# A change to a kernel

A Trainium2 kernel in Tile for eight cores. Each change is traced through the code before it is run; then its result is given, and at the end why.

## The reference

~~~python
import numpy as np
import jax
import jax.numpy as jnp
def _softmax(x, axis=-1):
    return jax.nn.softmax(x, axis=axis)
def _gelu(x):
    return jax.nn.gelu(x, approximate=True)
def _silu(x):
    return jax.nn.silu(x)
def _sigmoid(x):
    return jax.nn.sigmoid(x)
def _layernorm(x, axis=-1, eps=1e-05):
    m = jnp.mean(x, axis=axis, keepdims=True)
    v = jnp.var(x, axis=axis, keepdims=True)
    return (x - m) / jnp.sqrt(v + eps)
def _scatter_add(tgt, idx, src, axis=0):
    return tgt.at[idx].add(src)
def _segment_sum(src, seg, n):
    return jax.ops.segment_sum(src, seg, n)
kernel_name = 'mk_xattn_seq_d1_seqx_r2_879c67'
def setup_float32(seed: int=0):
    np.random.seed(seed)
    _w = jnp.asarray
    def _rec_inputs():
        import jax
        import jax.numpy as jnp
        _rk = jax.random.key(0)
        x = 7.22e-05 + 1 * jax.random.normal(jax.random.fold_in(_rk, 1), (32, 256, 1024), jnp.float32)
        _lenS = 256 - jax.random.randint(jax.random.fold_in(_rk, 7), (32,), 0, max(1, 256 // 4) + 1, jnp.int32)
        _lenS2 = 256 - jax.random.randint(jax.random.fold_in(_rk, 8), (32,), 0, max(1, 256 // 4) + 1, jnp.int32)
        _ctx_2048P = jax.random.normal(jax.random.fold_in(_rk, 11), (32, 16, 1024), jnp.float32)
        _ctx_2048c = jax.random.dirichlet(jax.random.fold_in(_rk, 511), 0.3 * jnp.ones((16,), jnp.float32), (32, 256))
        _ctx_2048t = jnp.einsum('bsk,bkd->bsd', _ctx_2048c, _ctx_2048P)
        _ctx_2048t = _ctx_2048t * jax.lax.rsqrt(jnp.mean(jnp.square(_ctx_2048t)) + 1e-12) * 0.953939
        ctx_2048 = 4.13588e-05 + 0.999923 * (_ctx_2048t + 0.3 * jax.random.normal(jax.random.fold_in(_rk, 611), (32, 256, 1024), jnp.float32))
        return (x, ctx_2048)
    x, ctx_2048 = _rec_inputs()
    def _L0_xattn_setup():
        import jax, jax.numpy as jnp
        import numpy as np
        B, C, N = (8, 256, 1024)
        key = jax.random.key(0)
        ks = jax.random.split(key, 7)
        s = 1.0 / np.sqrt(C)
        return {'x': jax.random.normal(ks[0], (B, C, N), dtype=jnp.float32), 'y': jax.random.normal(ks[1], (B, C, N), dtype=jnp.float32), 'w_qk': jax.random.normal(ks[2], (C, C), dtype=jnp.float32) * s, 'w_v': jax.random.normal(ks[3], (C, C), dtype=jnp.float32) * s, 'b_v': jax.random.normal(ks[4], (C,), dtype=jnp.float32) * s, 'w_t': jax.random.normal(ks[5], (C, C), dtype=jnp.float32) * s, 'b_t': jax.random.normal(ks[6], (C,), dtype=jnp.float32) * s}
    _L0_xattn_all = _L0_xattn_setup()
    _L0_xattn_in = {k: v for k, v in _L0_xattn_all.items() if k in ('w_qk', 'w_v', 'b_v', 'w_t', 'b_t')}
    del _L0_xattn_all
    return {'x': x, 'ctx_2048': ctx_2048, 'L0_xattn_w_qk': _L0_xattn_in['w_qk'], 'L0_xattn_w_v': _L0_xattn_in['w_v'], 'L0_xattn_b_v': _L0_xattn_in['b_v'], 'L0_xattn_w_t': _L0_xattn_in['w_t'], 'L0_xattn_b_t': _L0_xattn_in['b_t']}
def reference_float32(x, ctx_2048, L0_xattn_w_qk, L0_xattn_w_v, L0_xattn_b_v, L0_xattn_w_t, L0_xattn_b_t):
    import jax
    import jax.numpy as jnp
    def _L0_xattn_ref(x, y, w_qk, w_v, b_v, w_t, b_t):
        import jax, jax.numpy as jnp
        import numpy as np
        B, C, N = (8, 256, 1024)
        x_q = jnp.einsum('oc,bcn->bno', w_qk, y)
        x_k = jnp.einsum('oc,bcn->bon', w_qk, x)
        x_v = jnp.einsum('oc,bcn->bon', w_v, x) + b_v[None, :, None]
        energy = jnp.einsum('bnc,bcm->bnm', x_q, x_k)
        attention = jax.nn.softmax(energy, axis=-1)
        attention = attention / (1e-07 + attention.sum(axis=1, keepdims=True))
        x_r = jnp.einsum('bcn,bnm->bcm', x_v, attention)
        x_r = jax.nn.relu(jnp.einsum('oc,bcn->bon', w_t, x - x_r) + b_t[None, :, None])
        return x + x_r
    x = _L0_xattn_ref(x, ctx_2048, L0_xattn_w_qk, L0_xattn_w_v, L0_xattn_b_v, L0_xattn_w_t, L0_xattn_b_t)
    return x
_drawn_inputs = setup_float32
def setup_float32(seed=0):
    import zlib
    import numpy as np
    out = dict(_drawn_inputs(seed))
    spreads = {}
    factors = {}
    for name, (base, spread) in spreads.items():
        noise = np.random.default_rng([zlib.crc32(name.encode()), seed]).standard_normal(out[name].shape)
        drawn = base * np.exp(spread * noise) if base else spread * noise
        out[name] = jnp.asarray(drawn.astype(out[name].dtype))
    for name, factor in factors.items():
        out[name] = (out[name] * factor).astype(out[name].dtype)
    return out
def setup_inputs():
    return {k: jnp.asarray(v).astype(jnp.bfloat16) for k, v in setup_float32(0).items()}
def reference(**inputs):
    out = reference_float32(**{k: v.astype(jnp.float32) for k, v in inputs.items()})
    return jax.tree.map(lambda v: v.astype(jnp.bfloat16), out)
~~~

## The kernel

This version passes the check below.

~~~python
import concourse.bass as bass
from concourse import mybir
from concourse.libnrt import (
    PhysicalAddress,
    get_dma_mask_from_physical,
    logical_to_physical_core_id,
)
from concourse.masks import make_identity
BF = mybir.dt.bfloat16
F32 = mybir.dt.float32
ALU = mybir.AluOpType
ACTF = mybir.ActivationFunctionType
ENG = mybir.EngineType
AX = mybir.AxisListType
NB = 4
DRAM_B = 1
NQ = 4
QW = 256
VP = 264
N_ARMS = 128
N_WARM = 4
def input_shard_spec():
    s = (("core_a", "core_b", "hbm"), None, None)
    return {"x": s, "ctx_2048": s}
def _route(arm, r):
    base = arm.logical - arm.logical % 8
    me = logical_to_physical_core_id(arm.logical, arm.node_id_4, trn_type="TRN2")
    to = logical_to_physical_core_id(base + r, arm.node_id_4, trn_type="TRN2")
    pa = PhysicalAddress.from_phys(to, node_id=arm.node_id_4)
    return pa, get_dma_mask_from_physical(me, to)
def kernel(tc, ins, outs):
    nc = tc.nc
    x, y = ins["x"], ins["ctx_2048"]
    w_qk, w_v, b_v = ins["L0_xattn_w_qk"], ins["L0_xattn_w_v"], ins["L0_xattn_b_v"]
    w_t, b_t = ins["L0_xattn_w_t"], ins["L0_xattn_b_t"]
    out = outs[0]
    with (
        tc.tile_pool(name="const", bufs=1) as cp,
        tc.tile_pool(name="big", bufs=1) as bp,
        tc.tile_pool(name="kxp", bufs=2) as kxp,
        tc.tile_pool(name="ep", bufs=18) as ep,
        tc.tile_pool(name="vp", bufs=2) as vp,
        tc.tile_pool(name="zp", bufs=6) as zp,
        tc.tile_pool(name="st", bufs=8) as st,
        tc.tile_pool(name="pe", bufs=3, space=bass.MemoryType.PSUM) as pe,
        tc.tile_pool(name="pz", bufs=1, space=bass.MemoryType.PSUM) as pz,
        tc.tile_pool(name="pm", bufs=1, space=bass.MemoryType.PSUM) as pm,
        tc.tile_pool(name="dram", bufs=1, space=bass.MemoryType.DRAM) as dp,
    ):
        land = {}
        for b in range(NB):
            for q in range(NQ):
                if b < DRAM_B:
                    land[b, q] = dp.tile([128, 7, 2, QW], BF, name=f"land{b}_{q}")
                else:
                    land[b, q] = bp.tile([128, 7, 2, QW], BF, name=f"land{b}_{q}")
        wqk = cp.tile([128, 2, 256], BF, name="wqk")
        wv = cp.tile([128, 2, 256], BF, name="wv")
        wt = cp.tile([128, 2, 256], BF, name="wt")
        bv = cp.tile([128, 2], BF, name="bv")
        btb = cp.tile([128, 256], BF, name="btb")
        xs = [bp.tile([128, 2, 1024], BF, name=f"xs{b}") for b in range(NB)]
        ys = [bp.tile([128, 2, 1024], BF, name=f"ys{b}") for b in range(NB)]
        xv = [x[b].rearrange("(k p) m -> p k m", p=128) for b in range(NB)]
        yv = [y[b].rearrange("(k p) m -> p k m", p=128) for b in range(NB)]
        nc.sync.dma_start(out=wqk[:], in_=w_qk.rearrange("(k p) c -> p k c", p=128))
        for h in range(2):
            nc.scalar.dma_start(out=xs[0][:, :, h * 512:(h + 1) * 512], in_=xv[0][:, :, h * 512:(h + 1) * 512])
        for h in range(2):
            nc.sync.dma_start(out=ys[0][:, :, h * 512:(h + 1) * 512], in_=yv[0][:, :, h * 512:(h + 1) * 512])
        for t, w in ((wt, w_t), (wv, w_v)):
            nc.sync.dma_start(out=t[:], in_=w.rearrange("(k p) c -> p k c", p=128))
        with nc.allow_non_contiguous_dma(reason="256 bias elements"):
            nc.sync.dma_start(out=bv[:], in_=b_v.rearrange("(k p) -> p k", p=128))
        nc.sync.dma_start(out=btb[:], in_=b_t.rearrange("(o c) -> o c", o=1).to_broadcast([128, 256]))
        for b in range(1, NB):
            nc.sync.dma_start(out=xs[b][:], in_=xv[b])
            nc.sync.dma_start(out=ys[b][:], in_=yv[b])
        ident = cp.tile([128, 128], BF, name="ident")
        make_identity(nc, ident[:])
        warm = cp.tile([128, 512], BF, name="warm")
        tiny = cp.tile([128, 1], F32, name="tiny")
        negI = cp.tile([128, 128], BF, name="negI")
        bvb = cp.tile([128, 2, 128], BF, name="bvb")
        G = cp.tile([128, 2, 256], BF, name="G")
        wtT = cp.tile([128, 2, 256], BF, name="wtT")
        UT = cp.tile([128, 2, 256], BF, name="UT")
        ubn = cp.tile([128, 256], F32, name="ubn")
        cub = cp.tile([128, 256], F32, name="cub")
        kx, E, rs, vs, zt, res = {}, {}, {}, {}, {}, {}
        late = []
        def flush():
            for fn in late:
                fn()
            late.clear()
        def project_k(b, ct, h, p):
            for k in range(2):
                nc.tensor.matmul(p, lhsT=G[:, k, ct * 128:(ct + 1) * 128],
                                 rhs=xs[b][:, k, h * 512:(h + 1) * 512], start=k == 0, stop=k == 1)
        def energy(b, i):
            e = pe.tile([128, 1024], F32, name="e")
            for h in range(2):
                for k in range(2):
                    nc.tensor.matmul(e[:, h * 512:(h + 1) * 512], lhsT=ys[b][:, k, i * 128:(i + 1) * 128],
                                     rhs=kx[b][:, k, h * 512:(h + 1) * 512], start=k == 0, stop=k == 1)
            return e
        def softmax(b, i, e):
            nm = st.tile([128, 1], F32, name="nm")
            nc.vector.tensor_reduce(nm[:], e[:], axis=AX.X, op=ALU.max, negate=True)
            et = ep.tile([128, 1024], BF, name="E")
            s = st.tile([128, 1], F32, name="s")
            nc.scalar.activation(et[:], e[:], ACTF.Exp, bias=nm[:], accum_out=s[:])
            E[b, i] = et
            rs[b, i] = s
        def row_weight(b, i):
            if i == 0:
                vs[b] = vp.tile([128, 8, VP], BF, name="vs")
            r = st.tile([128, 1], F32, name="r")
            nc.vector.reciprocal(r[:], rs[b, i][:])
            nc.vector.tensor_copy(vs[b][:, i, 256:257], r[:])
            rs[b, i] = r
        def project_v(b, i, p):
            for k in range(2):
                nc.tensor.matmul(p, lhsT=xs[b][:, k, i * 128:(i + 1) * 128], rhs=UT[:, k],
                                 start=k == 0, stop=k == 1)
            return lambda: nc.scalar.activation(vs[b][:, i, 0:256], p, ACTF.Copy, scale=rs[b, i][:])
        def attend(b, i):
            if b < NB - 1:
                z = pz.tile([128, 257], F32, name="z")
            else:
                z = pe.tile([128, 1024], F32, name="e")
            for n in range(8):
                nc.tensor.matmul(z[:, 0:257], lhsT=E[b, n][:, i * 128:(i + 1) * 128], rhs=vs[b][:, n, 0:257],
                                 start=n == 0, stop=n == 7)
            c = st.tile([128, 1], F32, name="c")
            nc.vector.tensor_scalar_add(c[:], z[:, 256:257], 1e-7)
            rc = st.tile([128, 1], F32, name="rc")
            nc.vector.reciprocal(rc[:], c[:])
            d = st.tile([128, 256], F32, name="d")
            nc.vector.scalar_tensor_tensor(out=d[:], in0=ubn[:], scalar=rc[:], in1=cub[:],
                                           op0=ALU.mult, op1=ALU.add)
            t = zp.tile([128, 256], BF, name="zt")
            nc.vector.scalar_tensor_tensor(out=t[:], in0=z[:, 0:256], scalar=rc[:], in1=d[:],
                                           op0=ALU.mult, op1=ALU.add)
            zt[b, i] = t
        def final(b, q):
            f = pm.tile([128, 2, QW], F32, name="mm")
            ms = slice(q * QW, (q + 1) * QW)
            for ot in range(2):
                osl = slice(ot * 128, (ot + 1) * 128)
                for k in range(2):
                    nc.tensor.matmul(f[:, ot], lhsT=wtT[:, k, osl], rhs=xs[b][:, k, ms],
                                     start=k == 0, stop=False)
                for j in range(2):
                    nc.tensor.matmul(f[:, ot, j * 128:(j + 1) * 128], lhsT=zt[b, 2 * q + j][:, osl],
                                     rhs=negI[:], start=False, stop=j == 1)
            res[b, q] = bp.tile([128, 2, QW], BF, name=f"res{b}_{q}")
            late.append(lambda: nc.vector.scalar_tensor_tensor(
                out=res[b, q][:], in0=f[:], scalar=0.0, in1=xs[b][:, :, ms], op0=ALU.max, op1=ALU.add))
        with tc.manual_schedule(engines={ENG.PE, ENG.DVE, ENG.Activation}):
            nc.vector.memset(warm[:], 0.0)
            nc.scalar.activation(tiny[:], warm[:, 0:1], ACTF.Exp)
            nc.vector.tensor_scalar_mul(negI[:], ident[:], -1.0)
            wp = pe.tile([128, 1024], F32, name="e")
            for _ in range(N_WARM):
                nc.tensor.matmul(wp[:, 0:512], lhsT=warm[:, 0:128], rhs=warm[:], start=True, stop=True)
            g0 = pm.tile([128, 256], F32, name="mm")
            g1 = pz.tile([128, 256], F32, name="z")
            for ct, g in enumerate((g0, g1)):
                for k in range(2):
                    nc.tensor.matmul(g[:], lhsT=wqk[:, k, ct * 128:(ct + 1) * 128], rhs=wqk[:, k],
                                     start=k == 0, stop=k == 1)
            nc.scalar.copy(G[:, 0], g0[:])
            nc.vector.tensor_copy(G[:, 1], g1[:])
            kx[0] = kxp.tile([128, 2, 1024], BF, name="kx")
            for h in range(2):
                p = pe.tile([128, 2, 512], F32, name="e")
                hs = slice(h * 512, (h + 1) * 512)
                for ct in range(2):
                    project_k(0, ct, h, p[:, ct])
                nc.scalar.copy(kx[0][:, 0, hs], p[:, 0])
                nc.vector.tensor_copy(kx[0][:, 1, hs], p[:, 1])
            for s in range(8 * NB + 11):
                b, i = divmod(s, 8)
                if b < NB:
                    e = energy(b, i)
                if s == 0:
                    tp = pz.tile([128, 2, 2, 128], BF, name="z")
                    for k in range(2):
                        for c in range(2):
                            nc.tensor.transpose(tp[:, c, k], wt[:, k, c * 128:(c + 1) * 128], ident[:])
                if s == 1:
                    u = pm.tile([128, 2, 256], F32, name="mm")
                    for ct in range(2):
                        for k in range(2):
                            nc.tensor.matmul(u[:, ct], lhsT=wv[:, k, ct * 128:(ct + 1) * 128], rhs=wtT[:, k],
                                             start=k == 0, stop=k == 1)
                    nc.scalar.copy(UT[:], u[:])
                    ub = pz.tile([128, 256], F32, name="z")
                    for k in range(2):
                        nc.tensor.matmul(ub[:], lhsT=bvb[:, k], rhs=wtT[:, k], start=k == 0, stop=k == 1)
                lag = 2 if s < 8 else 1
                flush()
                if 1 <= s <= 8 * NB:
                    row_weight(*divmod(s - 1, 8))
                if lag <= s <= 8 * NB:
                    vn = [s - lag] if s != 8 else [s - 2, s - 1]
                    for v, pool in zip(vn, (pm, pz)):
                        p = pool.tile([128, 256], F32, name="mm" if pool is pm else "z")
                        project_v(v // 8, v % 8, p[:])()
                if b < NB:
                    softmax(b, i, e)
                if s == 0:
                    nc.vector.tensor_copy(wtT[:], tp[:].rearrange("p a b c -> p a (b c)"))
                    for k in range(2):
                        nc.vector.tensor_copy(bvb[:, k], bv[:, k:k + 1].to_broadcast([128, 128]))
                if s == 1:
                    nc.vector.tensor_scalar_mul(ubn[:], ub[:], -1e-7)
                    nc.vector.tensor_tensor(out=cub[:], in0=ub[:], in1=btb[:], op=ALU.subtract)
                if s >= 9 and s - 9 < 8 * NB:
                    attend(*divmod(s - 9, 8))
                part = (i - 3 if b == 0 else i / 2) if b + 1 < NB else -1
                if part in (0, 1, 2, 3):
                    ct, h = int(part) % 2, int(part) // 2
                    if part == 0:
                        kx[b + 1] = kxp.tile([128, 2, 1024], BF, name="kx")
                    if b == 0:
                        p = pz.tile([128, 512], F32, name="z")
                        cp_ = nc.vector.tensor_copy
                    else:
                        p = pm.tile([128, 512], F32, name="mm")
                        cp_ = nc.scalar.copy
                    project_k(b + 1, ct, h, p[:])
                    late.append(lambda o=kx[b + 1][:, ct, h * 512:(h + 1) * 512], p=p, cp_=cp_: cp_(o, p[:]))
                q = s - 9 - 1
                if q >= 0 and q % 2 == 1 and q < 8 * NB:
                    final(q // 8, (q % 8) // 2)
            flush()
        chunks = [(b, q) for b in range(NB) for q in range(NQ)]
        allands = [land[c][:] for c in chunks]
        dst = out.rearrange("(r b) (k p) m -> b p r k m", b=NB, p=128)
        with tc.collective(replica_groups=[list(range(8))], shared_outs=allands, sems=len(chunks)) as cc:
            for arm in tc.SwitchCoreId([ENG.Pool, ENG.SP], n=N_ARMS):
                me = arm.logical % 8
                if me:
                    pa, mask = _route(arm, 0)
                    for j, (b, q) in enumerate(chunks):
                        cc.remote_dma(land[b, q][:, me - 1], res[b, q][:],
                                      remote_sem=cc.sems[j], pid=pa.pnc,
                                      routing_id=pa.rid, dma_engine_mask=mask)
                else:
                    cc.wait_entry_barrier(synchronizes=allands)
                    inc = 0
                    for r in range(1, 8):
                        base = arm.logical
                        me_p = logical_to_physical_core_id(base + r, arm.node_id_4, trn_type="TRN2")
                        to_p = logical_to_physical_core_id(base, arm.node_id_4, trn_type="TRN2")
                        inc += bin(get_dma_mask_from_physical(me_p, to_p)).count("1")
                    for j, (b, q) in enumerate(chunks):
                        ms = slice(q * QW, (q + 1) * QW)
                        nc.sync.dma_start(out=dst[b, :, 0, :, ms], in_=res[b, q][:])
                        cc.wait_inc(cc.sems[j], inc, acquire=[land[b, q][:]])
                        for k in range(2):
                            nc.sync.dma_start(out=dst[b, :, 1:8, k, ms], in_=land[b, q][:, :, k])
~~~

## The check

Each version is built for the chip and then run in the instruction-level simulator with its race detector on. The run must end, and the outputs must be finite and agree with the reference within bounds. A version can fail by a data race, a semaphore race, a deadlock, NaN or inf, wrong values, a read of memory that it has not written, or a refusal by the build. The simulator fills memory that was never written with NaN and refuses most reads of bytes that still belong to an earlier tile. Tile gives a tile its slot at its first write; tiles of one tag take their slots in the order in which the code first writes them, while other ready work may be reordered; a deadlock over slots is found when the kernel is built.

## Change 1, to the kernel above

~~~diff
--- before.py
+++ after.py
@@ -85,7 +85,7 @@
         G = cp.tile([128, 2, 256], BF, name="G")
         wtT = cp.tile([128, 2, 256], BF, name="wtT")
         UT = cp.tile([128, 2, 256], BF, name="UT")
-        ubn = cp.tile([128, 256], F32, name="ubn")
+        eps_row = cp.tile([128, 257], F32, name="eps_row")
         cub = cp.tile([128, 256], F32, name="cub")
         kx, E, rs, vs, zt, res = {}, {}, {}, {}, {}, {}
         late = []
@@ -102,7 +102,7 @@
             for h in range(2):
                 for k in range(2):
                     nc.tensor.matmul(e[:, h * 512:(h + 1) * 512], lhsT=ys[b][:, k, i * 128:(i + 1) * 128],
-                                     rhs=kx[b][:, k, h * 512:(h + 1) * 512], start=k == 0, stop=k == 1)
+                                     rhs=kx[b, k, h][:], start=k == 0, stop=k == 1)
             return e
         def softmax(b, i, e):
             nm = st.tile([128, 1], F32, name="nm")
@@ -124,23 +124,21 @@
                 nc.tensor.matmul(p, lhsT=xs[b][:, k, i * 128:(i + 1) * 128], rhs=UT[:, k],
                                  start=k == 0, stop=k == 1)
             return lambda: nc.scalar.activation(vs[b][:, i, 0:256], p, ACTF.Copy, scale=rs[b, i][:])
-        def attend(b, i):
+        def attend_banks(b):
             if b < NB - 1:
                 z = pz.tile([128, 257], F32, name="z")
             else:
                 z = pe.tile([128, 1024], F32, name="e")
+            nc.scalar.copy(z[:, 0:257], eps_row[:])
+            return z
+        def attend(b, i, z):
             for n in range(8):
                 nc.tensor.matmul(z[:, 0:257], lhsT=E[b, n][:, i * 128:(i + 1) * 128], rhs=vs[b][:, n, 0:257],
-                                 start=n == 0, stop=n == 7)
-            c = st.tile([128, 1], F32, name="c")
-            nc.vector.tensor_scalar_add(c[:], z[:, 256:257], 1e-7)
+                                 start=False, stop=n == 7, skip_group_check=True)
             rc = st.tile([128, 1], F32, name="rc")
-            nc.vector.reciprocal(rc[:], c[:])
-            d = st.tile([128, 256], F32, name="d")
-            nc.vector.scalar_tensor_tensor(out=d[:], in0=ubn[:], scalar=rc[:], in1=cub[:],
-                                           op0=ALU.mult, op1=ALU.add)
+            nc.vector.reciprocal(rc[:], z[:, 256:257])
             t = zp.tile([128, 256], BF, name="zt")
-            nc.vector.scalar_tensor_tensor(out=t[:], in0=z[:, 0:256], scalar=rc[:], in1=d[:],
+            nc.vector.scalar_tensor_tensor(out=t[:], in0=z[:, 0:256], scalar=rc[:], in1=cub[:],
                                            op0=ALU.mult, op1=ALU.add)
             zt[b, i] = t
         def final(b, q):
@@ -159,6 +157,7 @@
                 out=res[b, q][:], in0=f[:], scalar=0.0, in1=xs[b][:, :, ms], op0=ALU.max, op1=ALU.add))
         with tc.manual_schedule(engines={ENG.PE, ENG.DVE, ENG.Activation}):
             nc.vector.memset(warm[:], 0.0)
+            nc.vector.memset(eps_row[:, 256:257], 1e-7)
             nc.scalar.activation(tiny[:], warm[:, 0:1], ACTF.Exp)
             nc.vector.tensor_scalar_mul(negI[:], ident[:], -1.0)
             wp = pe.tile([128, 1024], F32, name="e")
@@ -172,14 +171,15 @@
                                      start=k == 0, stop=k == 1)
             nc.scalar.copy(G[:, 0], g0[:])
             nc.vector.tensor_copy(G[:, 1], g1[:])
-            kx[0] = kxp.tile([128, 2, 1024], BF, name="kx")
             for h in range(2):
-                p = pe.tile([128, 2, 512], F32, name="e")
-                hs = slice(h * 512, (h + 1) * 512)
                 for ct in range(2):
-                    project_k(0, ct, h, p[:, ct])
-                nc.scalar.copy(kx[0][:, 0, hs], p[:, 0])
-                nc.vector.tensor_copy(kx[0][:, 1, hs], p[:, 1])
+                    if h == 0:
+                        p = pe.tile([128, 1024], F32, name="e")
+                    else:
+                        p = (pm, pz)[ct].tile([128, 512], F32, name=("mm", "z")[ct])
+                    project_k(0, ct, h, p[:, 0:512])
+                    kx[0, ct, h] = kxp.tile([128, 512], BF, name=f"kx{ct}{h}")
+                    (nc.vector.tensor_copy if ct else nc.scalar.copy)(kx[0, ct, h][:], p[:, 0:512])
             for s in range(8 * NB + 11):
                 b, i = divmod(s, 8)
                 if b < NB:
@@ -201,7 +201,10 @@
                         nc.tensor.matmul(ub[:], lhsT=bvb[:, k], rhs=wtT[:, k], start=k == 0, stop=k == 1)
                 lag = 2 if s < 8 else 1
                 flush()
-                if 1 <= s <= 8 * NB:
+                att = divmod(s - 9, 8) if 9 <= s < 8 * NB + 9 else None
+                if att:
+                    z = attend_banks(att[0])
+                if 8 <= s <= 8 * NB:
                     row_weight(*divmod(s - 1, 8))
                 if lag <= s <= 8 * NB:
                     vn = [s - lag] if s != 8 else [s - 2, s - 1]
@@ -210,28 +213,27 @@
                         project_v(v // 8, v % 8, p[:])()
                 if b < NB:
                     softmax(b, i, e)
+                if 1 <= s < 8:
+                    row_weight(0, s - 1)
                 if s == 0:
                     nc.vector.tensor_copy(wtT[:], tp[:].rearrange("p a b c -> p a (b c)"))
                     for k in range(2):
                         nc.vector.tensor_copy(bvb[:, k], bv[:, k:k + 1].to_broadcast([128, 128]))
                 if s == 1:
-                    nc.vector.tensor_scalar_mul(ubn[:], ub[:], -1e-7)
+                    nc.vector.tensor_scalar_mul(eps_row[:, 0:256], ub[:], -1e-7)
                     nc.vector.tensor_tensor(out=cub[:], in0=ub[:], in1=btb[:], op=ALU.subtract)
-                if s >= 9 and s - 9 < 8 * NB:
-                    attend(*divmod(s - 9, 8))
+                if att:
+                    attend(*att, z)
                 part = (i - 3 if b == 0 else i / 2) if b + 1 < NB else -1
                 if part in (0, 1, 2, 3):
                     ct, h = int(part) % 2, int(part) // 2
-                    if part == 0:
-                        kx[b + 1] = kxp.tile([128, 2, 1024], BF, name="kx")
                     if b == 0:
                         p = pz.tile([128, 512], F32, name="z")
-                        cp_ = nc.vector.tensor_copy
                     else:
                         p = pm.tile([128, 512], F32, name="mm")
-                        cp_ = nc.scalar.copy
                     project_k(b + 1, ct, h, p[:])
-                    late.append(lambda o=kx[b + 1][:, ct, h * 512:(h + 1) * 512], p=p, cp_=cp_: cp_(o, p[:]))
+                    kx[b + 1, ct, h] = kxp.tile([128, 512], BF, name=f"kx{ct}{h}")
+                    late.append(lambda o=kx[b + 1, ct, h][:], p=p: nc.vector.tensor_copy(o, p[:]))
                 q = s - 9 - 1
                 if q >= 0 and q % 2 == 1 and q < 8 * NB:
                     final(q // 8, (q % 8) // 2)
~~~

### Trace

1. The diff, in order.
- `ubn` is replaced by `eps_row` `[128, 257]` F32.
- `energy` reads `kx[b, k, h][:]`.
- `attend_banks` takes z (tag z, or tag e for b = 3) and ScalarE copies `eps_row` into columns 0..256.
- `attend` has `start=False` on all eight matmuls. `c` and `d` are gone, and the reciprocal reads column 256 directly.
- `eps_row[:, 256:257]` is memset to 1e-7.
- The first kx projections use one e tile per ct for h=0, and mm/z for h=1. kx becomes four tags of `[128, 512]`.
- `attend_banks` runs before `row_weight` and `project_v`.
- `row_weight` for s = 1..7 moves after `softmax`.
- `eps_row[:, 0:256]` is written at s=1.
- Later kx copies all go to VectorE.

2. kx names. `energy(0, 0)` reads `kx[0, k, h]` for four keys, all written in the double loop before s=0. For b+1, the b=0 parts fall at s=3,4,5,6 with keys (0,0),(1,0),(0,1),(1,1). Their copies are flushed at s=4..7, and the first reader is `energy(1, 0)` at s=8. For b=1 the parts fall at i=0,2,4,6 and the last flush is i=7, before the next block. With two slots per tag, `kx[2]` takes the slot of `kx[0]`, whose last reader was s=7. This closes.

3. PSUM space. pe holds 3 x 2 banks, pz one, pm one: eight in all, and each tile fits. In the prologue, h=1 uses mm and z after the G copies have read g0 and g1. The e tag sees wp, p, p, then energies, each freed by a copy already written in the code. No cycle.

4. Does moving `row_weight` break a read of `rs` or `vs`? At s=1, `row_weight(0, 0)` takes vs and writes r. At s=2, `project_v` of row 0 uses that r. At s=7 it uses row 5, whose r dates from s=6. At s=8, `row_weight(0, 7)` comes before `project_v` of rows 6 and 7, and row 6 was done at s=7. Each exists before use, and column 256 of row 7 is written before s=9. Closed.

5. Is `eps_row` whole before its first read? VectorE writes column 256 at the start and 0..255 at s=1 from ub. The first ScalarE read is at s=9, and Tile orders it. The operands are legal: ScalarE writes F32 to PSUM, and `reciprocal` and `scalar_tensor_tensor` take only one PSUM tensor input.

6. Could the new z copy deadlock? At s=10 ScalarE's copy into z waits for VectorE's last read of the s=9 z. That read belongs to `attend` at s=9 and depends on PE work of s=9, whose vs and E were already produced. Nothing in it waits on s=10. For b=3, z shares three e slots with the energies. At s=33 the last energy was s=31 and its softmax has been written. This does not hang.

7. Does a matmul without start add onto the ScalarE seed? The Trainium skill's PSUM page says ScalarE and VectorE writes neither set nor clear `has_written`. A matmul without `first_mm` adds where the bit is set and overwrites where it is clear, while `first_mm` clears the whole 2 KiB bank and sets only the columns it writes. So the last start matmul in each bank decides, for columns 0..256.

8. The pz bank by hand. ub at s=1 writes 256 columns with start. The kx projections at s=3..6 write 512 columns with start: all bits set. At s=8, `vn = [s - 2, s - 1]` is [6, 7] and `zip(vn, (pm, pz))` gives row 7 a `[128, 256]` tile in pz. `project_v` starts with `start=k == 0`: the bank's bits are cleared and only 0..255 are set. Column 256 is left clear. The s=8 kx part uses pm, since b=1, so nothing else touches pz before s=9.

9. At s=9 ScalarE writes the seed, with 1e-7 in column 256. Matmul n=0 adds in columns 0..255, but in column 256 it overwrites and sets the bit. Then n=1..7 add. Result: columns 0..255 hold the sum minus 1e-7*ub, while column 256 holds the bare column sum S without 1e-7.

10. Later trips. From s=10 to s=32 only z tiles use pz, all without start, so bits 0..256 stay set and the seed counts. For b=3 the e banks were last started by `energy` over all 512 columns of each bank, so column 256 is set there too. The fault is confined to b=0, i=0 on every core: 128 positions in 256 channels.

11. Does the lost 1e-7 matter? Energies contract 256 channels, with spread about 20 and row maxima near 70. ctx is built from 16 prototypes, so a few positions win most rows and many columns should have S far below 1e-7, around exp(-30). The reference then gives an x_r near zero. Here rc = 1/S, and the seeded term -1e-7*ub*rc grows to many times ub instead of staying at most ub, while the projected sum becomes a full normalised average. relu passes the positive half to the output. S would need to approach exp(-88) to give inf, which looks less likely than large finite errors.

12. Weighing. The moved row weights and split kx close. The z seed is sound except at its first use, where the cleared bit follows on every schedule because tag z tenants come in written order. No builder refusal is visible. The forecast is wrong values in the first 128 columns of each core's first batch. The remaining doubt is how small S is on this data, with inf as the lesser alternative.

Verdict before the run: it gives wrong values (chance of passing: 9 in 100).

### Result

The version gave wrong values.

~~~text
AssertionError: relative error 5.629687e+01 > 2e-2
assert 56.2968678663367 < 0.02
~~~

## Trying a fix

Steps 8 to 10 found it: row 7's projection in `pz` leaves column 256 clear, so the first `z` loses 1e-7 there, giving the relative error 5.629687e+01 (56.2968678663367 asserted) against 2e-2. Projecting row 7 in `pm` keeps the bits of the 512-column `kx` projection at s=6.

~~~diff
--- before.py
+++ after.py
@@ -209,6 +209,6 @@
                 if lag <= s <= 8 * NB:
                     vn = [s - lag] if s != 8 else [s - 2, s - 1]
-                    for v, pool in zip(vn, (pm, pz)):
-                        p = pool.tile([128, 256], F32, name="mm" if pool is pm else "z")
+                    for v in vn:
+                        p = pm.tile([128, 256], F32, name="mm")
                         project_v(v // 8, v % 8, p[:])()
                 if b < NB:
~~~

The last start in `pz` before s=9 now covers 512 columns, so the first seed is added in columns 0 to 256; later `z` tiles keep those bits. At s=8 the one `pm` bank holds rows 6, 7 and the next `kx` part in turn. Each wait points to a copy already written, so no cycle arises and no space is added. A second, hidden numerical fault is the remaining risk, and looks small. Chance of passing: 90 in 100.

The patched version passed the check.

The run confirms that keeping row 7 out of `pz` cures the seed fault; the patched version was not run on a chip. It gives up one overlap: at s=8 row 7's projection waits until row 6 has been copied out of `pm`. A zero matmul with `start=True` over `z[:, 0:257]` before the first seed would also do. "later `z` tiles keep those bits" fails for batch 3, whose tiles use e banks set by energies.

## Why change 1 failed

Before the change, `start=n == 0` made the bank's history irrelevant, and `tensor_scalar_add` put in the 1e-7 after the matmuls. A chip would be harmed too: the page reports these bit rules measured on trn2, though this kernel was not run there.

The trace in hindsight. The forecast was right, with the real cause. Steps 7 to 9 decided it: "Column 256 is left clear", then "in column 256 it overwrites and sets the bit".

One side remark is false and one is too short; neither touches the verdict. Step 3 says that each e tile is "freed by a copy already written in the code". Only the two `p` tiles are: `wp` has no reader at all, and each energy tile is freed by the `tensor_reduce` and the Exp activation in `softmax`. The conclusion that there is no cycle still holds. Step 7 says that the last start matmul in each bank decides, but later matmuls without start set bits too, as steps 9 and 10 then use: column 256 is set from the first matmul of s = 9 onward.

Step 11's size of S, resting on "a few positions win most rows", was a guess about the data. The result settles whether inf was reported: it was a finite error. S itself was not printed. Step 10's confinement to b = 0, i = 0 agrees with the patched version, which moves only the s = 8 projection of row 7 out of `pz`, leaves every later z tile as it was, and passes.

To carry over. When ScalarE or VectorE seeds a PSUM accumulation with values other than zero and its matmuls drop `start=True`, find the last instruction that cleared bits in that bank before each seeded tile, the first above all. It is a start matmul or a transpose. Check that it and the matmuls after it leave the bit of every seeded column set. A seed of zero is right either way, since adding onto it and overwriting it give the same value.
